# A change to a kernel

A Trainium2 kernel in Tile. Each change is traced through the code before it is run; then its result is given, and at the end why.

## The inputs

The reference program's inputs, by name, type and shape:

~~~text
L0_attn_x: float32 [2, 1024, 512]
L0_attn_ln_gamma: float32 [512]
L0_attn_ln_beta: float32 [512]
L0_attn_W_in: float32 [512, 8]
L0_attn_b_in: float32 [8]
L0_attn_decay_logit: float32 [8]
L0_attn_W_out: float32 [8, 512]
L0_attn_b_out: float32 [512]
L0_attn_D_skip: float32 [512]
L0_attn_W_down: float32 [512, 8]
L0_attn_b_down: float32 [8]
L0_attn_W_up: float32 [8, 512]
L0_attn_b_up: float32 [512]
L0_ffn_W1: float32 [2048, 512]
L0_ffn_W2: float32 [512, 2048]
L0_ffn_W3: float32 [2048, 512]
L1_attn_W_qkv: float32 [1536, 512]
L1_attn_b_qkv: float32 [1536]
L1_attn_W_out: float32 [512, 512]
L1_attn_b_out: float32 [512]
L1_ffn_w_gate: float32 [512, 2048]
L1_ffn_w_up: float32 [512, 2048]
L1_ffn_w_down: float32 [2048, 512]
~~~

## The kernel

This version passes the check below.

~~~python
import math
from contextlib import ExitStack
import concourse.bass as bass
import concourse.tile as tile
from concourse import mybir
from concourse.masks import make_identity
from concourse._compat import with_exitstack
F32 = mybir.dt.float32
BF16 = mybir.dt.bfloat16
AF = mybir.ActivationFunctionType
ALU = mybir.AluOpType
PSUM = bass.MemoryType.PSUM
P = 128
B, S, D = 2, 1024, 512
N = B * S
TT = 512
NTT = N // TT
NJ = TT // P
KC = D // P
HID = 2048
G = 4
GW = HID // G
NC = HID // P
R = 8
NH, HD = 16, 32
HG = NH * HD // P
QT = S // P
EPS = 1e-5
MASKED = -1e30
@with_exitstack
def two_layers(ctx: ExitStack, tc: tile.TileContext, t: dict, out: bass.AP):
    nc = tc.nc
    cst = ctx.enter_context(tc.tile_pool(name="cst", bufs=1))
    res = ctx.enter_context(tc.tile_pool(name="res", bufs=1))
    wp = ctx.enter_context(tc.tile_pool(name="wp", bufs=1))
    sm = ctx.enter_context(tc.tile_pool(name="sm", bufs=3))
    ps = ctx.enter_context(tc.tile_pool(name="ps", bufs=2, space=PSUM))
    def ps_wide(name):
        return ps.tile([P, 2, 512], F32, tag="wide", name=name, bufs=3)
    def ps_out(name):
        return ps.tile([P, 512], F32, tag="out", name=name, bufs=2)
    def ps_tr(name):
        return ps.tile([P, 4, P], F32, tag="wide", name=name, bufs=3)
    x1 = [res.tile([P, NJ, D], F32, tag=f"x1_{i}", name=f"x1_{i}") for i in range(NTT)]
    def load_x(i):
        nc.sync.dma_start(
            out=x1[i], in_=t["x"][i * TT : (i + 1) * TT, :].rearrange("(j p) d -> p j d", p=P)
        )
    def load_cols(w, g, tag, pool=wp):
        sb = pool.tile([P, KC, GW], F32, tag=tag, name=f"{tag}_{w}_{g}", bufs=1)
        nc.sync.dma_start(
            out=sb,
            in_=t[w][:, g * GW : (g + 1) * GW].rearrange("(k p) h -> p k h", p=P),
        )
        return sb
    load_x(0)
    w1 = {0: load_cols("W1T", 0, "wA")}
    w3 = {0: load_cols("W3T", 0, "wB")}
    load_x(1)
    ident = cst.tile([P, P], F32, name="ident")
    make_identity(nc, ident)
    mhalf = cst.tile([P, 4], F32, name="mhalf")
    nc.gpsimd.memset(mhalf, -0.5)
    bqk = cst.tile([P, 2 * HG], F32, name="bqk")
    nc.scalar.dma_start(out=bqk, in_=t["bqk"])
    def rstd_of(mv, n, name):
        ve = sm.tile([P, 4], F32, tag="ve", name=f"ve_{name}")
        nc.vector.tensor_scalar_add(ve[:, :n], mv[:, :n, 1], EPS)
        rs = sm.tile([P, 4], F32, tag="rs", name=f"rs_{name}")
        nc.gpsimd.tensor_tensor(rs[:, :n], ve[:, :n], mhalf[:, :n], ALU.pow)
        return rs
    def normalize(dst, src, n, name):
        st = sm.tile([P, 4, 6], F32, tag="st", name=f"st_{name}")
        mv = sm.tile([P, 4, 2], F32, tag="mv", name=f"mv_{name}")
        for j in range(n):
            nc.vector.bn_stats(st[:, j, :], src[:, j, :])
            nc.vector.bn_aggr(mv[:, j, :], st[:, j, :])
        rs = rstd_of(mv, n, name)
        for j in range(n):
            nc.vector.tensor_scalar(
                dst[:, j, :], src[:, j, :], mv[:, j, 0:1], rs[:, j : j + 1],
                ALU.subtract, ALU.mult,
            )
    def transpose_rows(dst, src, n, j0, name):
        for j in range(n):
            pt = ps_tr(f"pt_{name}_{j}")
            for k in range(KC):
                nc.tensor.transpose(pt[:, k, :], src[:, j, k * P : (k + 1) * P], ident)
            d = dst[:, :, (j0 + j) * P : (j0 + j + 1) * P]
            if j % 2:
                nc.scalar.copy(d, pt)
            else:
                nc.vector.tensor_copy(d, pt)
    def gate_up(h, wa, wb, xt, c, name):
        gu = ps_wide(f"gu_{name}_{c}")
        for half, w in ((0, wa), (1, wb)):
            for k in range(KC):
                nc.tensor.matmul(
                    gu[:, half, :], w[:, k, c * P : (c + 1) * P], xt[:, k, :],
                    start=(k == 0), stop=(k == KC - 1),
                )
        nc.scalar.activation(h[:, c, :], gu[:, 0, :], AF.Silu)
        nc.vector.tensor_mul(h[:, c, :], h[:, c, :], gu[:, 1, :])
    def down(h, wd, i, name, store=False):
        for j in range(NJ):
            po = ps_out(f"po_{name}_{j}")
            for c in range(4):
                nc.tensor.matmul(
                    po, h[:, c, j * P : (j + 1) * P], wd[c],
                    start=(c == 0), stop=(c == 3),
                )
            nc.vector.tensor_add(x1[i][:, j, :], x1[i][:, j, :], po)
            if store:
                r = i * TT + j * P
                nc.sync.dma_start(out=out[r : r + P, :], in_=x1[i][:, j, :])
    xt = {}
    with tc.tile_pool(name="a", bufs=1) as a:
        def bcast(name, pool=a):
            sb = pool.tile([P, D], F32, name=f"{name}_bc")
            nc.scalar.dma_start(out=sb, in_=t[name].partition_broadcast(P))
            return sb
        def per_row(name):
            sb = a.tile([R, 1], F32, name=f"{name}_sb")
            nc.scalar.dma_start(out=sb, in_=t[name])
            return sb
        def thin(name):
            sb = a.tile([P, KC, R], F32, name=f"{name}_sb")
            nc.scalar.dma_start(out=sb, in_=t[name])
            return sb
        def with_bias(w, b):
            sb = a.tile([R + 1, D], F32, name=f"{w}_aug")
            nc.scalar.dma_start(out=sb[:R, :], in_=t[w])
            nc.scalar.dma_start(out=sb[R : R + 1, :], in_=t[b])
            return sb
        gamma, beta, dskip = bcast("gamma"), bcast("beta"), bcast("dskip")
        w_in, w_down = thin("W_in"), thin("W_down")
        b_in, b_down, dlogit = per_row("b_in"), per_row("b_down"), per_row("decay")
        wo_aug, wup_aug = with_bias("W_out", "b_out"), with_bias("W_up", "b_up")
        decay = a.tile([R, 1], F32, name="decay_sig")
        nc.scalar.activation(decay, dlogit, AF.Sigmoid)
        had = ident
        step = 1
        while step < P:
            nxt = a.tile([P, P], F32, tag="had", name=f"had{step}", bufs=2)
            v0 = had.rearrange("p (n two h) -> p n two h", two=2, h=step)
            v1 = nxt.rearrange("p (n two h) -> p n two h", two=2, h=step)
            nc.vector.tensor_add(v1[:, :, 0, :], v0[:, :, 0, :], v0[:, :, 1, :])
            nc.vector.tensor_sub(v1[:, :, 1, :], v0[:, :, 0, :], v0[:, :, 1, :])
            had = nxt
            step *= 2
        w2h = res.tile([P, NC, D], F32, tag="big", name="w2h")
        def fwht_w2(q):
            cols = slice(q * P, (q + 1) * P)
            raw = a.tile([P, NC, P], F32, tag="hid", name=f"w2raw_{q}", bufs=2)
            nc.scalar.dma_start(
                out=raw, in_=t["W2T"][:, cols].rearrange("(c p) d -> p c d", p=P)
            )
            bufs = [
                a.tile([P, NC, P], F32, tag=tag, name=f"w2{tag}_{q}") for tag in ("xp", "y")
            ]
            for k in range(2):
                pw = ps_wide(f"pw_{q}_{k}")
                for m in range(2):
                    c = 8 * k + 4 * m
                    nc.tensor.matmul(
                        pw[:, m, :], had, raw[:, c : c + 4, :], start=True, stop=True
                    )
                nc.scalar.activation(
                    bufs[0][:, 8 * k : 8 * k + 8, :].rearrange("p c d -> p (c d)"),
                    pw.rearrange("p m d -> p (m d)"), AF.Copy, scale=1.0 / math.sqrt(HID),
                )
            src = bufs[0]
            for n, step in enumerate((1, 2, 4, 8)):
                dst = w2h[:, :, cols] if n == 3 else bufs[(n + 1) % 2]
                v0 = src.rearrange("p (n two h) d -> p n two h d", two=2, h=step)
                v1 = dst.rearrange("p (n two h) d -> p n two h d", two=2, h=step)
                nc.vector.tensor_add(v1[:, :, 0], v0[:, :, 0], v0[:, :, 1])
                nc.vector.tensor_sub(v1[:, :, 1], v0[:, :, 0], v0[:, :, 1])
                src = dst
        xn = {}
        def ln_in(i):
            xn[i] = a.tile([P, NJ, D], F32, tag="xn", name=f"xn_{i}", bufs=2)
            normalize(xn[i], x1[i], NJ, f"a{i}")
            xt[i] = res.tile([P, KC, TT], F32, tag=f"xt_{i}", name=f"xt0_{i}")
            transpose_rows(xt[i], xn[i], NJ, 0, f"a{i}")
        def affine(v):
            nc.gpsimd.tensor_mul(v, v, gamma.unsqueeze(1).to_broadcast([P, NJ, D]))
            nc.gpsimd.tensor_add(v, v, beta.unsqueeze(1).to_broadcast([P, NJ, D]))
        def rank8(w, src, name):
            srct = a.tile([P, KC, TT], F32, tag="srct", name=f"srct_{name}")
            transpose_rows(srct, src, NJ, 0, name)
            pu = ps_tr(f"pu_{name}").rearrange("p k c -> p (k c)")
            for k in range(KC):
                nc.tensor.matmul(
                    pu[:R, :], w[:, k, :], srct[:, k, :], start=(k == 0), stop=(k == KC - 1)
                )
            return pu
        def expand(y, ht, w, name):
            for j in range(NJ):
                pe = ps_tr(f"pe_{name}_{j}").rearrange("p k c -> p (k c)")
                nc.tensor.matmul(pe, ht[:, j * P : (j + 1) * P], w, start=True, stop=True)
                nc.vector.tensor_add(y[:, j, :], y[:, j, :], pe)
        scan = {}
        def branch(i):
            xp = a.tile([P, NJ, D], F32, tag="xp", name=f"xp_{i}")
            normalize(xp, xn[i], NJ, f"b{i}")
            affine(xp)
            pu = rank8(w_in, xp, f"u{i}")
            u = a.tile([R, TT], F32, tag="u", name=f"u_{i}")
            nc.scalar.activation(u, pu[:R, :], AF.Identity, bias=b_in)
            ht = a.tile([R + 1, TT], F32, tag="ht", name=f"ht_{i}", bufs=2)
            nc.gpsimd.memset(ht, 1.0)
            first = (i * TT) % S == 0
            nc.vector.tensor_tensor_scan(
                ht[:R, :], decay.to_broadcast([R, TT]), u,
                0.0 if first else scan[i - 1][:R, TT - 1 : TT], ALU.mult, ALU.add,
            )
            scan[i] = ht
            y = a.tile([P, NJ, D], F32, tag="y", name=f"y_{i}")
            nc.gpsimd.tensor_mul(y, xp, dskip.unsqueeze(1).to_broadcast([P, NJ, D]))
            nc.gpsimd.tensor_add(y, y, xn[i])
            expand(y, ht, wo_aug, f"o{i}")
            yp = a.tile([P, NJ, D], F32, tag="xp", name=f"yp_{i}")
            normalize(yp, y, NJ, f"c{i}")
            affine(yp)
            pf = rank8(w_down, yp, f"f{i}")
            hf = a.tile([R + 1, TT], F32, tag="hf", name=f"hf_{i}")
            nc.gpsimd.memset(hf, 1.0)
            nc.scalar.activation(hf[:R, :], pf[:R, :], AF.Relu, bias=b_down)
            expand(y, hf, wup_aug, f"p{i}")
            nc.gpsimd.tensor_add(x1[i], x1[i], y)
        def hidden(g, i):
            h = a.tile([P, 4, TT], F32, tag="hid", name=f"h0_{g}_{i}", bufs=2)
            for c in range(4):
                gate_up(h, w1[g], w3[g], xt[i], c, f"a{g}_{i}")
            return h
        ln_in(0)
        ln_in(1)
        for q in range(4):
            fwht_w2(q)
        load_x(2)
        load_x(3)
        waiting = None
        for g in range(G):
            if g + 1 < G:
                pool = wp if g % 2 else a
                w1[g + 1] = load_cols("W1T", g + 1, "wA", pool)
                w3[g + 1] = load_cols("W3T", g + 1, "wB", pool)
            for i in range(NTT):
                h = hidden(g, i)
                if waiting is not None:
                    wh, wg, wi = waiting
                    down(wh, [w2h[:, 4 * wg + c, :] for c in range(4)], wi, f"a{wg}_{wi}")
                waiting = (h, g, i)
                if g == 0:
                    branch(i)
                    if i + 2 < NTT:
                        ln_in(i + 2)
        wh, wg, wi = waiting
        down(wh, [w2h[:, 4 * wg + c, :] for c in range(4)], wi, f"a{wg}_{wi}")
    wg1 = {0: load_cols("gate", 0, "wA")}
    wu1 = {0: load_cols("up", 0, "wB")}
    with tc.tile_pool(name="b", bufs=1, reuse_waits="tile") as b:
        wqk = {}
        def load_qk(hg):
            wqk[hg] = b.tile([P, KC, 2, P], F32, tag="wqk", name=f"wqk_{hg}", bufs=2)
            for m in range(2):
                nc.sync.dma_start(
                    out=wqk[hg][:, :, m, :],
                    in_=t["WqkvT"][:, m * D + hg * P : m * D + (hg + 1) * P].rearrange(
                        "(k p) c -> p k c", p=P
                    ),
                )
        load_qk(0)
        load_qk(1)
        wv = b.tile([P, KC, D], F32, tag="wvo", name="wv")
        nc.sync.dma_start(
            out=wv, in_=t["WqkvT"][:, 2 * D :].rearrange("(k p) c -> p k c", p=P)
        )
        bv = b.tile([P, HG], F32, name="bv_col")
        nc.scalar.dma_start(out=bv, in_=t["bv"])
        bo = b.tile([P, D], F32, name="bo_bc")
        nc.scalar.dma_start(out=bo, in_=t["bo"].partition_broadcast(P))
        wout = None
        mask = b.tile([P, P], F32, name="mask")
        nc.gpsimd.memset(mask, 0.0)
        nc.gpsimd.affine_select(
            out=mask, in_=mask, compare_op=ALU.is_ge, fill=MASKED,
            base=0, pattern=[[-1, P]], channel_multiplier=1,
        )
        identb = b.tile([P, P], BF16, name="identb")
        nc.vector.tensor_copy(identb, ident)
        onesb = b.tile([P, P], BF16, name="onesb")
        nc.gpsimd.memset(onesb, 1.0)
        ones = b.tile([P, HD], F32, name="ones")
        nc.gpsimd.memset(ones, 1.0)
        parts3 = [b.tile([P, QT, 4, HD], BF16, name=f"parts_{i}") for i in range(2)]
        for z in parts3:
            nc.gpsimd.memset(z, 0.0)
        for i in range(NTT):
            xt[i] = res.tile([P, KC, TT], F32, tag=f"xt_{i}", name=f"xt1_{i}")
            for m in range(2):
                z = b.tile([P, 2, D], F32, tag="pt", name=f"z_{i}_{m}", bufs=4)
                normalize(z, x1[i][:, 2 * m : 2 * m + 2, :], 2, f"d{i}_{m}")
                transpose_rows(xt[i], z, 2, 2 * m, f"d{i}_{m}")
            nc.gpsimd.tensor_add(x1[i], x1[i], bo.unsqueeze(1).to_broadcast([P, NJ, D]))
        att = res.tile([P, HG, N], F32, tag="big", name="att")
        units = [(bb, hg) for bb in range(B) for hg in range(HG)]
        qk, vals = {}, {}
        def project(u, m):
            bb, hg = units[u]
            sb = b.tile([P, S], F32, tag=f"qk{m}", name=f"qk{m}_{u}", bufs=3)
            pq = ps_wide(f"pq_{u}_{m}")
            for n in range(2):
                for k in range(KC):
                    nc.tensor.matmul(
                        pq[:, n, :], wqk[hg][:, k, m, :], xt[2 * bb + n][:, k, :],
                        start=(k == 0), stop=(k == KC - 1),
                    )
            nc.scalar.activation(
                sb, pq.rearrange("p n c -> p (n c)"), AF.Identity,
                bias=bqk[:, m * HG + hg : m * HG + hg + 1],
            )
            qk[u, m] = sb
        def values(bb, n, half):
            if half == 0:
                vals[bb, n] = b.tile([P, NJ, D], F32, tag="v", name=f"v_{bb}_{n}", bufs=3)
            pv = ps_wide(f"pv_{bb}_{n}_{half}")
            for j in range(2):
                c = (2 * half + j) * P
                for k in range(KC):
                    nc.tensor.matmul(
                        pv[:, j, :], xt[2 * bb + n][:, k, c : c + P], wv[:, k, :],
                        start=(k == 0), stop=(k == KC - 1),
                    )
            nc.scalar.copy(vals[bb, n][:, 2 * half : 2 * half + 2, :], pv)
        tops, negs = {}, {}
        def maxima(u, qt, c):
            q, k = qk[u, 0], qk[u, 1]
            if qt == 0:
                tops[u] = sm.tile([P, 2, QT, 4], F32, tag="tops", name=f"tops_{u}", bufs=2)
            e = min((qt + 1) * P - c * 512, 512)
            pair = [ps_wide(f"m_{u}_{qt}_{c}_{p}") for p in range(2)]
            for h in range(4):
                rows = slice(h * HD, (h + 1) * HD)
                nc.tensor.matmul(
                    pair[h // 2][:, h % 2, :e], q[rows, qt * P : (qt + 1) * P],
                    k[rows, c * 512 : c * 512 + e], start=True, stop=True,
                )
            for p in range(2):
                if c == qt // 4:
                    d = pair[p][:, :, e - P : e]
                    nc.vector.tensor_add(d, d, mask.unsqueeze(1).to_broadcast([P, 2, P]))
                nc.vector.tensor_reduce(
                    out=tops[u][:, c, qt, 2 * p : 2 * p + 2], in_=pair[p][:, :, :e],
                    axis=mybir.AxisListType.X, op=ALU.max,
                )
        def shifts(u):
            top = tops.pop(u)
            nc.vector.tensor_tensor(
                top[:, 0, QT // 2 :], top[:, 0, QT // 2 :], top[:, 1, QT // 2 :], ALU.max
            )
            z = parts3[u % 2]
            rest = sm.tile([P, 2, QT, 4], F32, tag="rest", name=f"rest_{u}", bufs=2)
            nc.vector.tensor_scalar_mul(z[:, :, :, 0], top[:, 0], -1.0)
            nc.vector.scalar_tensor_tensor(
                rest[:, 0], top[:, 0], -1.0, z[:, :, :, 0], ALU.mult, ALU.subtract
            )
            nc.vector.tensor_copy(z[:, :, :, 1], rest[:, 0])
            nc.vector.tensor_sub(rest[:, 1], rest[:, 0], z[:, :, :, 1])
            nc.vector.tensor_copy(z[:, :, :, 2], rest[:, 1])
            px = ps.tile([P, QT, P], BF16, tag="wide", name=f"px_{u}", bufs=3)
            for qt in range(QT):
                nc.tensor.transpose(
                    px[:, qt, :], z[:, qt].rearrange("p h e -> p (h e)"), identb
                )
            negs[u] = b.tile([P, S], BF16, tag="neg", name=f"neg_{u}", bufs=2)
            nc.vector.tensor_copy(negs[u], px.rearrange("p t c -> p (t c)"))
        def weights(u, j, kt):
            q, k, neg = qk[u, 0], qk[u, 1], negs[u]
            name = f"{u}_{j}_{kt}"
            s = max(0, kt - 4 * j) * P
            cols = slice(j * 512 + s, (j + 1) * 512)
            pair = [ps_wide(f"s_{name}_{p}") for p in range(2)]
            for h in range(4):
                rows = slice(h * HD, (h + 1) * HD)
                nc.tensor.matmul(
                    pair[h // 2][:, h % 2, s:], k[rows, kt * P : (kt + 1) * P], q[rows, cols],
                    start=True, stop=False,
                )
            for h in range(4):
                rows = slice(h * HD, h * HD + 3)
                nc.tensor.matmul(
                    pair[h // 2][:, h % 2, s:], onesb[rows, :], neg[rows, cols],
                    start=False, stop=True,
                )
            got = []
            for p in range(2):
                pt = b.tile([P, 2, 512], F32, tag="pt", name=f"pt_{name}_{p}", bufs=4)
                nc.scalar.activation(
                    pt[:, :, s:], pair[p][:, :, s:], AF.Exp, scale=1.0 / math.sqrt(HD)
                )
                if kt >= 4 * j:
                    d = pt[:, :, s : s + P]
                    nc.gpsimd.affine_select(
                        out=d, in_=d, compare_op=ALU.is_ge, fill=0.0,
                        base=0, pattern=[[0, 2], [1, P]], channel_multiplier=-1,
                    )
                got.append(pt)
            return u, j, kt, s, got
        held = {}
        def gather(u, j, kt, s, pts):
            bb, hg = units[u]
            if kt == 0:
                held[u, j] = ps_out(f"o_{u}_{j}"), ps_out(f"w_{u}_{j}")
            po, pw = held[u, j]
            last = kt == 4 * j + 3
            v = vals[bb, kt // NJ][:, kt % NJ, hg * P : (hg + 1) * P]
            for dst, w in ((po, None), (pw, ones)):
                for h in range(4):
                    rows = slice(h * HD, (h + 1) * HD)
                    nc.tensor.matmul(
                        dst[rows, s:], v[:, rows] if w is None else w,
                        pts[h // 2][:, h % 2, s:], start=(kt == 0), stop=last,
                        tile_position=(0, h * HD),
                    )
            if last:
                inv = b.tile([P, 512], F32, tag="inv", name=f"inv_{u}_{j}")
                nc.vector.reciprocal(inv, pw)
                o = att[:, hg, bb * S + j * 512 : bb * S + (j + 1) * 512]
                nc.vector.tensor_mul(o, po, inv)
                nc.gpsimd.tensor_scalar_add(o, o, bv[:, hg : hg + 1])
        def load_out():
            nonlocal wout
            wout = b.tile([P, KC, D], F32, tag="wvo", name="wout")
            nc.sync.dma_start(out=wout, in_=t["WoutT"].rearrange("(k p) d -> p k d", p=P))
        def project_out(m):
            po = ps_wide(f"po_{m}")[:, 0, :]
            for k in range(KC):
                nc.tensor.matmul(
                    po, att[:, k, m * P : (m + 1) * P], wout[:, k, :],
                    start=(k == 0), stop=(k == KC - 1),
                )
            r = x1[m // NJ][:, m % NJ, :]
            nc.vector.tensor_add(r, r, po)
        first = [
            (u, qt, c) for u in range(len(units)) for qt in range(QT) for c in range(qt // 4 + 1)
        ]
        second = [
            (u, j, kt) for u in range(len(units)) for j in range(2) for kt in range(4 * j + 4)
        ]
        per, ahead = len(second) // len(units), 14
        between = {}
        for u in range(2, len(units)):
            between.setdefault(per * (u - 2) + 2, []).append((project, u, 0))
            between.setdefault(per * (u - 2) + 6, []).append((project, u, 1))
        for x in range(4):
            between.setdefault(per * 2 + 8 + 3 * x, []).append((values, 1, x // 2, x % 2))
        between.setdefault(per * 2 + 20, []).append((load_out,))
        for m in range(QT):
            between.setdefault(per * 4 + 6 + 4 * m, []).append((project_out, m))
        def do_first(n):
            u, qt, c = first[n]
            maxima(u, qt, c)
            if n + 1 == len(first) or first[n + 1][0] != u:
                shifts(u)
        for m in range(2):
            project(0, m)
        for x in range(4):
            values(0, x // 2, x % 2)
        for n in range(per):
            do_first(n)
            if n in (4, 8):
                project(1, n // 4 - 1)
        for n in range(per, ahead):
            do_first(n)
        behind = None
        for n, (u, j, kt) in enumerate(second):
            now = weights(u, j, kt)
            if behind is not None:
                gather(*behind)
            behind = now
            if n + ahead < len(first):
                do_first(n + ahead)
            for f, *args in between.pop(n, ()):
                if f is project and args[1] == 0:
                    load_qk(units[args[0]][1])
                f(*args)
        gather(*behind)
        for m in range(QT, N // P):
            project_out(m)
    with tc.tile_pool(name="c", bufs=2, reuse_waits="tile") as c_:
        wd_all = res.tile([P, G, 4, D], F32, tag="big", name="wd_all")
        wd = [wd_all[:, g] for g in range(G)]
        def load_down(g):
            nc.scalar.dma_start(
                out=wd[g],
                in_=t["down"][g * GW : (g + 1) * GW, :].rearrange("(p r) d -> p r d", r=4),
            )
        load_down(0)
        def sparse_hidden(g, i):
            name = f"c{g}_{i}"
            h = c_.tile([P, 4, TT], F32, tag="h", name=f"h_{name}")
            for r in range(4):
                gate_up(h, wg1[g], wu1[g], xt[i], r, name)
            ab = c_.tile([P, 4, TT], F32, tag="ab", name=f"ab_{name}")
            nc.scalar.activation(ab, h, AF.Abs)
            pair = ab.rearrange("p (q two) n -> p q two n", two=2)
            hi = c_.tile([P, 2, TT], F32, tag="hi", name=f"hi_{name}")
            lo = c_.tile([P, 2, TT], F32, tag="lo", name=f"lo_{name}")
            first = c_.tile([P, 4, TT], BF16, tag="first", name=f"first_{name}")
            win = first.rearrange("p (q two) n -> p q two n", two=2)
            nc.vector.tensor_tensor(hi, pair[:, :, 0], pair[:, :, 1], ALU.max)
            nc.vector.tensor_tensor(lo, pair[:, :, 0], pair[:, :, 1], ALU.min)
            nc.vector.tensor_tensor(win[:, :, 0], pair[:, :, 0], pair[:, :, 1], ALU.is_ge)
            nc.vector.tensor_tensor(win[:, :, 1], pair[:, :, 0], pair[:, :, 1], ALU.is_lt)
            both = c_.tile([P, 2, TT], BF16, tag="both", name=f"both_{name}")
            nc.vector.tensor_tensor(both[:, 0], lo[:, 0], hi[:, 1], ALU.is_ge)
            nc.vector.tensor_tensor(both[:, 1], lo[:, 1], hi[:, 0], ALU.is_gt)
            way = c_.tile([P, TT], BF16, tag="way", name=f"way_{name}")
            nc.vector.tensor_sub(way, both[:, 0], both[:, 1])
            wide = way.unsqueeze(1).to_broadcast([P, 2, TT])
            nc.vector.tensor_add(first[:, 0:2], first[:, 0:2], wide)
            nc.vector.tensor_sub(first[:, 2:4], first[:, 2:4], wide)
            nc.vector.scalar_tensor_tensor(h, first, 1.0, h, ALU.is_ge, ALU.mult)
            return h
        waiting = None
        for g in range(G):
            if g + 1 < G:
                load_down(g + 1)
            if g + 1 < G:
                pool = wp if g % 2 else c_
                wg1[g + 1] = load_cols("gate", g + 1, "wA", pool)
                wu1[g + 1] = load_cols("up", g + 1, "wB", pool)
            for i in range(NTT):
                h = sparse_hidden(g, i)
                if waiting is not None:
                    wh, wg, wi = waiting
                    down(wh, [wd[wg][:, r, :] for r in range(4)], wi, f"c{wg}_{wi}", wg == G - 1)
                waiting = (h, g, i)
        wh, wg, wi = waiting
        down(wh, [wd[wg][:, r, :] for r in range(4)], wi, f"c{wg}_{wi}", True)
def kernel(**inputs):
    import numpy as np
    import concourse.bacc as bacc
    from concourse.bass_utils import run_bass_kernel_spmd
    v = {name: np.asarray(a) for name, a in inputs.items()}
    def thin(w):
        return w.reshape(KC, P, R).transpose(1, 0, 2)
    def by_member(w):
        return w.reshape(D, G, P, 4).transpose(0, 1, 3, 2).reshape(D, HID)
    b_qkv = v["L1_attn_b_qkv"]
    given = {
        "x": v["L0_attn_x"].reshape(N, D),
        "gamma": v["L0_attn_ln_gamma"],
        "beta": v["L0_attn_ln_beta"],
        "dskip": v["L0_attn_D_skip"],
        "W_in": thin(v["L0_attn_W_in"]),
        "b_in": v["L0_attn_b_in"].reshape(R, 1),
        "decay": v["L0_attn_decay_logit"].reshape(R, 1),
        "W_out": v["L0_attn_W_out"],
        "b_out": v["L0_attn_b_out"].reshape(1, D),
        "W_down": thin(v["L0_attn_W_down"]),
        "b_down": v["L0_attn_b_down"].reshape(R, 1),
        "W_up": v["L0_attn_W_up"],
        "b_up": v["L0_attn_b_up"].reshape(1, D),
        "W1T": v["L0_ffn_W1"].T,
        "W3T": v["L0_ffn_W3"].T,
        "W2T": v["L0_ffn_W2"].T,
        "WqkvT": v["L1_attn_W_qkv"].T,
        "bqk": b_qkv[: 2 * D].reshape(2 * HG, P).T,
        "bv": b_qkv[2 * D :].reshape(HG, P).T,
        "WoutT": v["L1_attn_W_out"].T,
        "bo": v["L1_attn_b_out"],
        "gate": by_member(v["L1_ffn_w_gate"]),
        "up": by_member(v["L1_ffn_w_up"]),
        "down": v["L1_ffn_w_down"],
    }
    nc = bacc.Bacc("TRN2", target_bir_lowering=False, num_devices=1)
    arrays, aps = {}, {}
    for name, a in given.items():
        a = np.ascontiguousarray(a)
        arrays[f"in_{name}"] = a
        aps[name] = nc.dram_tensor(
            f"in_{name}", a.shape, mybir.dt.from_np(a.dtype), kind="ExternalInput"
        ).ap()
    out = nc.dram_tensor("out_x", (N, D), F32, kind="ExternalOutput").ap()
    with tile.TileContext(nc) as tc:
        two_layers(tc, aps, out)
    r = run_bass_kernel_spmd(nc, [arrays], core_ids=[0])
    return r.results[0]["out_x"].reshape(B, S, D)
~~~

## The check

Each version is built for the chip and then run in the instruction-level simulator with its race detector on. The run must end, and the outputs must be finite and agree with the reference within bounds. A version can fail by a data race, a semaphore race, a deadlock, NaN or inf, wrong values, a read of memory that it has not written, or a refusal by the build. The simulator fills memory that was never written with NaN and refuses most reads of bytes that still belong to an earlier tile. Tile gives a tile its slot at its first write; tiles of one tag take their slots in the order in which the code first writes them, while other ready work may be reordered; a deadlock over slots is found when the kernel is built. The race detector takes semaphore waits and drains, with what follows from them, as order. Queue order serves between TensorE's matmuls and transposes, except in the row-tile case below; on another engine it does not order a compute instruction's write after an earlier compute instruction's read, whatever the distance. It also counts as data races, when nothing orders them, two engines on one PSUM bank and 32-partition quadrant, reads included; two matmuls from different row tiles of one tiling mode into one bank and quadrant; and two Pool instructions in which different Q7 cores both read or both write the same 16 partitions, the cores being counted from each operand's start partition. A wait on an engine's compute instruction covers its earlier compute instructions. Most reads of SBUF or PSUM bytes last written under another tensor's name are refused, padding included.

## Change 1, to the kernel above

~~~diff
--- before.py
+++ after.py
@@ -32,13 +32,12 @@
     nc = tc.nc
     cst = ctx.enter_context(tc.tile_pool(name="cst", bufs=1))
     res = ctx.enter_context(tc.tile_pool(name="res", bufs=1))
-    wp = ctx.enter_context(tc.tile_pool(name="wp", bufs=1))
     sm = ctx.enter_context(tc.tile_pool(name="sm", bufs=3))
     ps = ctx.enter_context(tc.tile_pool(name="ps", bufs=2, space=PSUM))
     def ps_wide(name):
         return ps.tile([P, 2, 512], F32, tag="wide", name=name, bufs=3)
-    def ps_out(name):
-        return ps.tile([P, 512], F32, tag="out", name=name, bufs=2)
+    def ps_bank(name, which):
+        return ps.tile([P, 512], F32, tag=f"bank{which}", name=name, bufs=1)
     def ps_tr(name):
         return ps.tile([P, 4, P], F32, tag="wide", name=name, bufs=3)
     x1 = [res.tile([P, NJ, D], F32, tag=f"x1_{i}", name=f"x1_{i}") for i in range(NTT)]
@@ -46,17 +45,14 @@
         nc.sync.dma_start(
             out=x1[i], in_=t["x"][i * TT : (i + 1) * TT, :].rearrange("(j p) d -> p j d", p=P)
         )
-    def load_cols(w, g, tag, pool=wp):
-        sb = pool.tile([P, KC, GW], F32, tag=tag, name=f"{tag}_{w}_{g}", bufs=1)
+    def load_cols(pool, w, g, tag):
+        sb = pool.tile([P, KC, GW], F32, tag=tag, name=f"{tag}_{w}_{g}", bufs=2)
         nc.sync.dma_start(
             out=sb,
             in_=t[w][:, g * GW : (g + 1) * GW].rearrange("(k p) h -> p k h", p=P),
         )
         return sb
     load_x(0)
-    w1 = {0: load_cols("W1T", 0, "wA")}
-    w3 = {0: load_cols("W3T", 0, "wB")}
-    load_x(1)
     ident = cst.tile([P, P], F32, name="ident")
     make_identity(nc, ident)
     mhalf = cst.tile([P, 4], F32, name="mhalf")
@@ -103,7 +99,7 @@
         nc.vector.tensor_mul(h[:, c, :], h[:, c, :], gu[:, 1, :])
     def down(h, wd, i, name, store=False):
         for j in range(NJ):
-            po = ps_out(f"po_{name}_{j}")
+            po = ps_bank(f"po_{name}_{j}", j % 2)
             for c in range(4):
                 nc.tensor.matmul(
                     po, h[:, c, j * P : (j + 1) * P], wd[c],
@@ -115,6 +111,9 @@
                 nc.sync.dma_start(out=out[r : r + P, :], in_=x1[i][:, j, :])
     xt = {}
     with tc.tile_pool(name="a", bufs=1) as a:
+        w1 = {0: load_cols(a, "W1T", 0, "wA")}
+        w3 = {0: load_cols(a, "W3T", 0, "wB")}
+        load_x(1)
         def bcast(name, pool=a):
             sb = pool.tile([P, D], F32, name=f"{name}_bc")
             nc.scalar.dma_start(out=sb, in_=t[name].partition_broadcast(P))
@@ -148,7 +147,7 @@
             nc.vector.tensor_sub(v1[:, :, 1, :], v0[:, :, 0, :], v0[:, :, 1, :])
             had = nxt
             step *= 2
-        w2h = res.tile([P, NC, D], F32, tag="big", name="w2h")
+        w2h = a.tile([P, NC, D], F32, name="w2h")
         def fwht_w2(q):
             cols = slice(q * P, (q + 1) * P)
             raw = a.tile([P, NC, P], F32, tag="hid", name=f"w2raw_{q}", bufs=2)
@@ -243,9 +242,8 @@
         waiting = None
         for g in range(G):
             if g + 1 < G:
-                pool = wp if g % 2 else a
-                w1[g + 1] = load_cols("W1T", g + 1, "wA", pool)
-                w3[g + 1] = load_cols("W3T", g + 1, "wB", pool)
+                w1[g + 1] = load_cols(a, "W1T", g + 1, "wA")
+                w3[g + 1] = load_cols(a, "W3T", g + 1, "wB")
             for i in range(NTT):
                 h = hidden(g, i)
                 if waiting is not None:
@@ -258,8 +256,6 @@
                         ln_in(i + 2)
         wh, wg, wi = waiting
         down(wh, [w2h[:, 4 * wg + c, :] for c in range(4)], wi, f"a{wg}_{wi}")
-    wg1 = {0: load_cols("gate", 0, "wA")}
-    wu1 = {0: load_cols("up", 0, "wB")}
     with tc.tile_pool(name="b", bufs=1, reuse_waits="tile") as b:
         wqk = {}
         def load_qk(hg):
@@ -277,8 +273,8 @@
         nc.sync.dma_start(
             out=wv, in_=t["WqkvT"][:, 2 * D :].rearrange("(k p) c -> p k c", p=P)
         )
-        bv = b.tile([P, HG], F32, name="bv_col")
-        nc.scalar.dma_start(out=bv, in_=t["bv"])
+        bv = b.tile([P, D], F32, name="bv_bc")
+        nc.scalar.dma_start(out=bv, in_=t["bv"].partition_broadcast(P))
         bo = b.tile([P, D], F32, name="bo_bc")
         nc.scalar.dma_start(out=bo, in_=t["bo"].partition_broadcast(P))
         wout = None
@@ -300,40 +296,37 @@
         for i in range(NTT):
             xt[i] = res.tile([P, KC, TT], F32, tag=f"xt_{i}", name=f"xt1_{i}")
             for m in range(2):
-                z = b.tile([P, 2, D], F32, tag="pt", name=f"z_{i}_{m}", bufs=4)
+                z = b.tile([P, 2, D], F32, tag="pt", name=f"z_{i}_{m}", bufs=5)
                 normalize(z, x1[i][:, 2 * m : 2 * m + 2, :], 2, f"d{i}_{m}")
                 transpose_rows(xt[i], z, 2, 2 * m, f"d{i}_{m}")
             nc.gpsimd.tensor_add(x1[i], x1[i], bo.unsqueeze(1).to_broadcast([P, NJ, D]))
-        att = res.tile([P, HG, N], F32, tag="big", name="att")
+        att = {}
         units = [(bb, hg) for bb in range(B) for hg in range(HG)]
         qk, vals = {}, {}
-        def project(u, m):
+        def project(u, m, n):
             bb, hg = units[u]
-            sb = b.tile([P, S], F32, tag=f"qk{m}", name=f"qk{m}_{u}", bufs=3)
-            pq = ps_wide(f"pq_{u}_{m}")
-            for n in range(2):
-                for k in range(KC):
-                    nc.tensor.matmul(
-                        pq[:, n, :], wqk[hg][:, k, m, :], xt[2 * bb + n][:, k, :],
-                        start=(k == 0), stop=(k == KC - 1),
-                    )
+            if n == 0:
+                qk[u, m] = b.tile([P, S], F32, tag=f"qk{m}", name=f"qk{m}_{u}", bufs=3)
+            pq = ps_bank(f"pq_{u}_{m}_{n}", 1)
+            for k in range(KC):
+                nc.tensor.matmul(
+                    pq, wqk[hg][:, k, m, :], xt[2 * bb + n][:, k, :],
+                    start=(k == 0), stop=(k == KC - 1),
+                )
             nc.scalar.activation(
-                sb, pq.rearrange("p n c -> p (n c)"), AF.Identity,
+                qk[u, m][:, n * TT : (n + 1) * TT], pq, AF.Identity,
                 bias=bqk[:, m * HG + hg : m * HG + hg + 1],
             )
-            qk[u, m] = sb
-        def values(bb, n, half):
-            if half == 0:
+        def values(bb, n, j):
+            if j == 0:
                 vals[bb, n] = b.tile([P, NJ, D], F32, tag="v", name=f"v_{bb}_{n}", bufs=3)
-            pv = ps_wide(f"pv_{bb}_{n}_{half}")
-            for j in range(2):
-                c = (2 * half + j) * P
-                for k in range(KC):
-                    nc.tensor.matmul(
-                        pv[:, j, :], xt[2 * bb + n][:, k, c : c + P], wv[:, k, :],
-                        start=(k == 0), stop=(k == KC - 1),
-                    )
-            nc.scalar.copy(vals[bb, n][:, 2 * half : 2 * half + 2, :], pv)
+            pv = ps_bank(f"pv_{bb}_{n}_{j}", 1)
+            for k in range(KC):
+                nc.tensor.matmul(
+                    pv, xt[2 * bb + n][:, k, j * P : (j + 1) * P], wv[:, k, :],
+                    start=(k == 0), stop=(k == KC - 1),
+                )
+            nc.vector.tensor_add(vals[bb, n][:, j, :], pv, bv)
         tops, negs = {}, {}
         def maxima(u, qt, c):
             q, k = qk[u, 0], qk[u, 1]
@@ -396,7 +389,10 @@
                 )
             got = []
             for p in range(2):
-                pt = b.tile([P, 2, 512], F32, tag="pt", name=f"pt_{name}_{p}", bufs=4)
+                if kt == 0:
+                    pt = b.tile([P, 2, 512], F32, tag=f"acc{p}", name=f"acc_{name}_{p}", bufs=2)
+                else:
+                    pt = b.tile([P, 2, 512], F32, tag="pt", name=f"pt_{name}_{p}", bufs=5)
                 nc.scalar.activation(
                     pt[:, :, s:], pair[p][:, :, s:], AF.Exp, scale=1.0 / math.sqrt(HD)
                 )
@@ -408,38 +404,58 @@
                     )
                 got.append(pt)
             return u, j, kt, s, got
-        held = {}
+        held, sums = {}, {}
         def gather(u, j, kt, s, pts):
             bb, hg = units[u]
             if kt == 0:
-                held[u, j] = ps_out(f"o_{u}_{j}"), ps_out(f"w_{u}_{j}")
-            po, pw = held[u, j]
+                held[u, j] = ps_bank(f"o_{u}_{j}", 0)
+                sums[u, j] = pts
+            po = held[u, j]
             last = kt == 4 * j + 3
             v = vals[bb, kt // NJ][:, kt % NJ, hg * P : (hg + 1) * P]
-            for dst, w in ((po, None), (pw, ones)):
-                for h in range(4):
-                    rows = slice(h * HD, (h + 1) * HD)
-                    nc.tensor.matmul(
-                        dst[rows, s:], v[:, rows] if w is None else w,
-                        pts[h // 2][:, h % 2, s:], start=(kt == 0), stop=last,
-                        tile_position=(0, h * HD),
+            for h in range(4):
+                rows = slice(h * HD, (h + 1) * HD)
+                nc.tensor.matmul(
+                    po[rows, s:], v[:, rows], pts[h // 2][:, h % 2, s:],
+                    start=(kt == 0), stop=last, tile_position=(0, h * HD),
+                )
+            if kt:
+                for acc, pt in zip(sums[u, j], pts):
+                    nc.gpsimd.tensor_add(acc[:, :, s:], acc[:, :, s:], pt[:, :, s:])
+            if last:
+                if hg == 0:
+                    att[bb, j] = b.tile(
+                        [P, HG, 512], F32, tag="att", name=f"att_{bb}_{j}", bufs=3
                     )
-            if last:
-                inv = b.tile([P, 512], F32, tag="inv", name=f"inv_{u}_{j}")
-                nc.vector.reciprocal(inv, pw)
-                o = att[:, hg, bb * S + j * 512 : bb * S + (j + 1) * 512]
-                nc.vector.tensor_mul(o, po, inv)
-                nc.gpsimd.tensor_scalar_add(o, o, bv[:, hg : hg + 1])
+                nc.scalar.copy(att[bb, j][:, hg, :], po)
+        inv = {}
+        def total(u, j):
+            pw = ps_bank(f"w_{u}_{j}", 1)
+            for h in range(4):
+                rows = slice(h * HD, (h + 1) * HD)
+                nc.tensor.matmul(
+                    pw[rows, :], ones, sums[u, j][h // 2][:, h % 2, :],
+                    start=True, stop=True, tile_position=(0, h * HD),
+                )
+            inv[u, j] = b.tile([P, 512], F32, tag="inv", name=f"inv_{u}_{j}", bufs=1)
+            nc.scalar.copy(inv[u, j], pw)
+        def divide(u, j, q):
+            bb, hg = units[u]
+            r = inv[u, j][:, q * P : (q + 1) * P]
+            nc.vector.reciprocal(r, r)
+            if q == 3:
+                o = att[bb, j][:, hg, :]
+                nc.gpsimd.tensor_mul(o, o, inv[u, j])
         def load_out():
             nonlocal wout
             wout = b.tile([P, KC, D], F32, tag="wvo", name="wout")
             nc.sync.dma_start(out=wout, in_=t["WoutT"].rearrange("(k p) d -> p k d", p=P))
         def project_out(m):
-            po = ps_wide(f"po_{m}")[:, 0, :]
+            po = ps_bank(f"po_{m}", 1)
             for k in range(KC):
                 nc.tensor.matmul(
-                    po, att[:, k, m * P : (m + 1) * P], wout[:, k, :],
-                    start=(k == 0), stop=(k == KC - 1),
+                    po, att[m // QT, m // NJ % 2][:, k, m % NJ * P : (m % NJ + 1) * P],
+                    wout[:, k, :], start=(k == 0), stop=(k == KC - 1),
                 )
             r = x1[m // NJ][:, m % NJ, :]
             nc.vector.tensor_add(r, r, po)
@@ -451,27 +467,36 @@
         ]
         per, ahead = len(second) // len(units), 14
         between = {}
+        def put(n, *what):
+            between.setdefault(n, []).append(what)
+        for n, (u, j, kt) in enumerate(second):
+            if kt == 4 * j + 3:
+                put(n + 3, total, u, j)
+                for q in range(4):
+                    put(n + 4 + q // 2, divide, u, j, q)
         for u in range(2, len(units)):
-            between.setdefault(per * (u - 2) + 2, []).append((project, u, 0))
-            between.setdefault(per * (u - 2) + 6, []).append((project, u, 1))
+            put(per * (u - 2), load_qk, units[u][1])
+            for x in range(4):
+                put(per * (u - 2) + 2 + 2 * x, project, u, x // 2, x % 2)
         for x in range(4):
-            between.setdefault(per * 2 + 8 + 3 * x, []).append((values, 1, x // 2, x % 2))
-        between.setdefault(per * 2 + 20, []).append((load_out,))
+            put(per * 2 + 3 + 3 * x, values, 1, 0, x)
+            put(per * 4 + x, values, 1, 1, x)
+        put(per * 4 + 4, load_out)
         for m in range(QT):
-            between.setdefault(per * 4 + 6 + 4 * m, []).append((project_out, m))
+            put(per * 4 + 6 + m + max(0, m - 3), project_out, m)
         def do_first(n):
             u, qt, c = first[n]
             maxima(u, qt, c)
             if n + 1 == len(first) or first[n + 1][0] != u:
                 shifts(u)
-        for m in range(2):
-            project(0, m)
         for x in range(4):
-            values(0, x // 2, x % 2)
+            project(0, x // 2, x % 2)
+        for x in range(8):
+            values(0, x // 4, x % 4)
         for n in range(per):
             do_first(n)
-            if n in (4, 8):
-                project(1, n // 4 - 1)
+            if n % 3 == 2:
+                project(1, n // 6, n // 3 % 2)
         for n in range(per, ahead):
             do_first(n)
         behind = None
@@ -483,16 +508,19 @@
             if n + ahead < len(first):
                 do_first(n + ahead)
             for f, *args in between.pop(n, ()):
-                if f is project and args[1] == 0:
-                    load_qk(units[args[0]][1])
                 f(*args)
         gather(*behind)
+        for n in sorted(between):
+            for f, *args in between[n]:
+                f(*args)
         for m in range(QT, N // P):
             project_out(m)
     with tc.tile_pool(name="c", bufs=2, reuse_waits="tile") as c_:
-        wd_all = res.tile([P, G, 4, D], F32, tag="big", name="wd_all")
-        wd = [wd_all[:, g] for g in range(G)]
+        wg1 = {0: load_cols(c_, "gate", 0, "wA")}
+        wu1 = {0: load_cols(c_, "up", 0, "wB")}
+        wd = {}
         def load_down(g):
+            wd[g] = c_.tile([P, 4, D], F32, tag="wd", name=f"wd_{g}")
             nc.scalar.dma_start(
                 out=wd[g],
                 in_=t["down"][g * GW : (g + 1) * GW, :].rearrange("(p r) d -> p r d", r=4),
@@ -529,9 +557,8 @@
             if g + 1 < G:
                 load_down(g + 1)
             if g + 1 < G:
-                pool = wp if g % 2 else c_
-                wg1[g + 1] = load_cols("gate", g + 1, "wA", pool)
-                wu1[g + 1] = load_cols("up", g + 1, "wB", pool)
+                wg1[g + 1] = load_cols(c_, "gate", g + 1, "wA")
+                wu1[g + 1] = load_cols(c_, "up", g + 1, "wB")
             for i in range(NTT):
                 h = sparse_hidden(g, i)
                 if waiting is not None:
@@ -569,7 +596,7 @@
         "W2T": v["L0_ffn_W2"].T,
         "WqkvT": v["L1_attn_W_qkv"].T,
         "bqk": b_qkv[: 2 * D].reshape(2 * HG, P).T,
-        "bv": b_qkv[2 * D :].reshape(HG, P).T,
+        "bv": b_qkv[2 * D :],
         "WoutT": v["L1_attn_W_out"].T,
         "bo": v["L1_attn_b_out"],
         "gate": by_member(v["L1_ffn_w_gate"]),
~~~

### Trace

**Step 1. The diff in order.**
- `wp` is removed. `ps_out` (tag `out`, 2 slots) becomes `ps_bank` (tags `bank0`, `bank1`, one slot each).
- `load_cols` takes a pool and uses `bufs=2`; layer 0 gate weights go to pool `a`.
- `down` alternates banks by `j % 2`. `w2h` moves from `res` to `a`.
- `bv` becomes a `[P, D]` broadcast added in `values`; the host array becomes 1-D.
- `pt` goes from 4 to 5 slots; new tags `acc0`, `acc1` (2 each), `att` (3), `inv` (1, kept).
- `project`, `values`, `project_out` now use one `bank1` tile per call.
- `gather` loses the ones-matmul; Pool adds weights into `acc`; `total` and `divide` are new.
- The `between` schedule is rewritten, with a flush after the loop.
- Phase c: `wg1`, `wu1`, `wd` live in `c_`; `wd` has 2 slots.

**Step 2. Space.** PSUM holds 3 × 2 banks of `wide` plus `bank0` and `bank1`, 8 in all.

Pool b in bytes per partition: wqk 8192, wvo 8192, bv and bo 4096, mask/identb/onesb/ones 1152, parts 4096, pt 20480, acc 16384, qk 24576, v 24576, neg 4096, inv 2048, att 24576, which is 142464. Add res 65536, cst 576, sm 1600: 210176. The limit is about 208 KiB, so about 2,650 remain.

Phase a: a's old 93568, plus 16384 and 32768 moved in, plus 65536 + 2176, is 210432. Before the change it was the same sum over other pools, and that build fitted. Phase c needs 112640 plus 67712. Space closes.

**Step 3. `acc` lifetime.** `second` gives each unit j=0 with 4 trips and j=1 with 8, so `per` is 12. `acc` for (0,0) is written at n=0, `sums` is set in the gather at n=1, and the last kt (n=3) is gathered at n=4. `total(0,0)` is put at 3+3=6. (0,1) takes the second slot at n=4; (1,0) wants the first again at n=12. The tightest case is (0,1), ending at 11: total at 14, (1,0) starts at 12, and (1,1) reuses the slot at 16. Every reuse follows its `total`.

Values: at kt=0, `s = max(0, 0 - 4*j) * P` is 0, so all 512 columns of `acc` are written. The kt=0 value matmuls read `acc` in code before `if kt:` adds to it, and the access is tracked as write-after-read. Later adds touch only `[:, :, s:]`, exactly the columns written in `pt`. The sum excludes masked columns through the `affine_select`.

**Step 4. `total` and `divide`.** Four matmuls, each K=128 and M=32, write `pw[rows, :]` with `start=True` in their own quadrant. The Trainium skill's PSUM page makes the zero region bank × quadrants written, so none clears another's bits. All sit on row tile 0. ACT copies `pw` into `inv` in full, VectorE takes reciprocals in four quarters, and at `q == 3` Pool multiplies SBUF by SBUF, so Pool never sees PSUM.

Could the single `inv` slot be asked for early? The last divide is at e+5; the next total is at least e+4+3 = e+7. No.

**Step 5. `att`, four tiles in three slots.** (0,0) is first written at n=4, (0,1) at 12, (1,0) at n=52 (unit 4's last j=0 trip is 51). (1,1) is first written by the gather at n=60 and needs (0,0) released. Its readers are `project_out(0..3)` at 54, 55, 56, 57, all earlier. They need unit 3's divides: j=0 ends at 39, divides 43 and 44; j=1 ends at 47, divides 51 and 52. m=4 at 59 reads (0,1), complete by then.

The last group ends at 95: total key 98, divides 99 and 100, beyond the loop. Does anything run them? `for n in sorted(between)` does, after the final gather and before `project_out(8..15)`.

**Step 6. `wvo`, `v`, `wqk`, `qk`.** `values(1,1,x)` runs at 48 to 51, `load_out` at 52, first use 54. `vals[1,1]` is first written at 48 and reuses `vals[0,0]`, last read by the gather at n=44. It is first needed by kt=4 of unit 4, n=56, gathered at 57. `vals[1,0]` comes at 27 to 36, used from 49.

`project(2,..)` runs at 2, 4, 6, 8; `maxima(2)` begins at `n + ahead` = 24, n=10. `project(3,0,0)` at 14 reuses unit 0's slot, last read by weights at 11. Unit 1 in the prologue: n=2, 5, 8, 11 give (0,0), (0,1), (1,0), (1,1), before `do_first(12)`. `load_qk` at 0 precedes its project at 2, and at 24 the slot it takes was last used at 8.

**Step 7. `bank0` and `bank1`.** `held` keeps `bank0` from kt=0 to the ACT copy, and the next group's kt=0 comes after. Each `bank1` user is evacuated in the same call, so none is held across calls, and steps 3 to 6 show no user waiting on later code. Row-tiled score matmuls stay in `wide`, so `bank1` sees row tile 0 only.

**Step 8. Bias.** Attention weights sum to 1 after division, so adding bv to V equals adding it to the result. `values` indexes columns d and the broadcast is over d, which agree. `pv` is the only PSUM input. The host slice has 512 entries, as `gamma` has.

**Step 9. `wd` with two slots.** `load_down(2)` is coded at the start of g=1, yet `down` for (0,3), which reads `wd[0]`, comes after `sparse_hidden(1, 0)`. Can this lock? If the ACT queue stopped at that DMA, the four `gate_up` calls would run out of `wide` slots and `down` would never be reached.

However, the slot is given at the first write and other ready work may be reordered. `h(1,0)` needs (0,2)'s slot, freed by a `down` already coded; Silu and `down(0,3)` need nothing from `wd[2]`. No dependence cycle exists, so the load can be placed after that `down`. `wA` and `wB` do not have this shape: their readers at g−1 are all coded earlier.

**Step 10. Unwritten or stale bytes.** `wd`, `wA`, `att` and `inv` are fully written before each read. `w2h` is filled by four `fwht_w2` calls before the first `down`. Pool reuse across phases rests on `reuse_waits="tile"`, whose inside is not printed.

**Step 11. Weighing.** No certain fault is found. The riskiest new access is the `wd[g + 1]` load ahead of `down` on `wd[g - 1]`, closed by the absence of any dependence of that `down` on the load. The next is `att[1,1]` at n=60, closed by `put(per * 4 + 6 + m + max(0, m - 3), project_out, m)`. The forecast is a pass, with a slot deadlock as the main alternative.

Verdict before the run: it passes the check (chance of passing: 80 in 100).

### Result

The version passed the check. It also gave the right result on a Trainium2 chip.

## Why change 1 passed

A near version deadlocked:

~~~text
DeadlockException: Deadlock detected!
Tile wout_4232 (needed by I-4233, InstDMACopy from kernel.py::452) is waiting for a slot of tag 'wvo' of pool 'b' (bufs=1); all of that tag's slots are held by wv_2071.
Tile wqk_3_4860 (needed by I-4861, InstDMACopy from kernel.py::264) is waiting for a slot of tag 'wqk' of pool 'b' (bufs=2); all of that tag's slots are held by wqk_1_3922, wqk_2_4382.
Tile v_1_1_3882 (needed by I-3888, InstTensorTensor from kernel.py::329) is waiting for a slot of tag 'v' of pool 'b' (bufs=3); all of that tag's slots are held by v_0_0_2326, v_0_1_2351, v_1_0_3562.
[cut]
~~~

From that version to this one:

~~~diff
--- before.py
+++ after.py
@@ -479,9 +479,10 @@
             for x in range(4):
                 put(per * (u - 2) + 2 + 2 * x, project, u, x // 2, x % 2)
-        for x in range(8):
-            put(per * 2 + 3 + 2 * x, values, 1, x // 4, x % 4)
-        put(per * 2 + 20, load_out)
+        for x in range(4):
+            put(per * 2 + 3 + 3 * x, values, 1, 0, x)
+            put(per * 4 + x, values, 1, 1, x)
+        put(per * 4 + 4, load_out)
         for m in range(QT):
-            put(per * 4 + 2 * m + (m >= NJ), project_out, m)
+            put(per * 4 + 6 + m + max(0, m - 3), project_out, m)
         def do_first(n):
             u, qt, c = first[n]
~~~

The place that decided it is the fourth `v` tile in three slots. `vals[1,1]` is first written by `values(1, 1, 0)`, and its slot is that of `vals[0,0]`, whose last reader is the gather of unit 3's kt=3 with j=1. That trip is n=43, gathered at n=44. `put(per * 4 + x, values, 1, 1, x)` puts the write at n=48 to 51, after it, and before the first need: kt=4 of unit 4 is n=56, gathered at 57.

The near version used `per * 2 + 3 + 2 * x`, so x=4, the first `values(1, 1, ...)`, fell at n=35. Unit 3 starts at n=36, so readers of `v_0_0` were still to be coded. The message shows it: `v_1_1_3882` waits while `v_0_0_2326`, `v_0_1_2351` and `v_1_0_3562` hold the three slots.

The other two lines are likely consequences. Without that add, `pv` keeps the single `bank1`, so later `total` and `project` calls wait. Unfinished `values` keep `wv`, which `wout_4232` waits for, and unfinished projections keep `wqk_1_3922` and `wqk_2_4382`, which `wqk_3_4860` waits for. A stalled `total` holds `acc` and so the weights and gathers that would free `v_0_0`.

The rule is from the code and the message: a tile's first write must not need a slot whose remaining readers wait, through other slots or banks, on that write. Readers that are only coded later do no harm, as the `wd[g + 1]` load shows.

The trace in hindsight. The forecast was right. Step 6 decided it: it set the write of `vals[1,1]` at 48 against the last gather of `vals[0,0]` at n=44, and its need at 57. Step 11 ranked the `wd` load and `att[1,1]` as riskiest and passed over the `v` slots, though step 6 had closed them. The pass settles the doubt of step 9, since Tile built the `wd[g + 1]` load without a cycle, and step 10's unprinted `reuse_waits="tile"` raised no refusal here.

To carry over. When a schedule table moves first writes of tiles that share a tag, list for each the trip of its first write and the trip of the last read of the tile whose slot it takes; where one call also holds a single PSUM bank, check that the readers do not wait on that bank.
